# A change to a kernel

A Trainium2 kernel in Tile for eight cores. Each change is traced through the code before it is run; then its result is given, and at the end why.

## The inputs

From the reference program:

~~~python
kernel_name = 'mk_flamingo_gated_d1_seqx_r8_37eb9a'
~~~

The reference program's inputs, by name, type and shape, before any split over the cores:

~~~text
x: bfloat16 [8, 100, 128]
ctx_512: bfloat16 [8, 1444, 64]
g_xattn: bfloat16 [1]
g_ffn: bfloat16 [1]
L0_xattn_Wq: bfloat16 [128, 1024]
L0_xattn_Wk: bfloat16 [64, 1024]
L0_xattn_Wv: bfloat16 [64, 1024]
L0_xattn_Wo: bfloat16 [1024, 128]
L0_xattn_bo: bfloat16 [128]
L0_ffn_w_gate: bfloat16 [352, 128]
L0_ffn_w_up: bfloat16 [352, 128]
L0_ffn_w_down: bfloat16 [128, 352]
~~~

## The kernel

This version passes the check below. Lines that stand in the diff are not repeated here, as marked.

~~~python
# ... lines 1 to 299 stand in the diff
~~~

## The check

Each version is built for the chip and then run in the instruction-level simulator with its race detector on. The run must end, and the outputs must be finite and agree with the reference within bounds. A version can fail by a data race, a semaphore race, a deadlock, NaN or inf, wrong values, a read of memory that it has not written, or a refusal by the build. The simulator fills memory that was never written with NaN and refuses most reads of bytes that still belong to an earlier tile. Tile gives a tile its slot at its first write; tiles of one tag take their slots in the order in which the code first writes them, while other ready work may be reordered; a deadlock over slots is found when the kernel is built.

## Change 1, to the kernel above

~~~diff
--- before.py
+++ after.py
@@ -1,299 +1,407 @@
+import math
 from concourse import bass, mybir
 from concourse.masks import make_identity
 F32 = mybir.dt.float32
 BF16 = mybir.dt.bfloat16
 F16 = mybir.dt.float16
 I32 = mybir.dt.int32
-U16 = mybir.dt.uint16
 ALU = mybir.AluOpType
 ACT = mybir.ActivationFunctionType
 AX = mybir.AxisListType
+ET = mybir.EngineType
 NB, N, D = 8, 100, 128
 M, C = 1444, 64
 MT, MR = 11, 36
 IF = 352
+IS = IF // 8
+ALL = ("core_a", "core_b", "hbm")
 def input_shard_spec():
     return {
-        "x": (("core_a", "core_b", "hbm"), None, None),
-        "ctx_512": (("core_a", "core_b", "hbm"), None, None),
+        "x": (ALL, None, None),
+        "ctx_512": (ALL, None, None),
+        "L0_ffn_w_gate": (ALL, None),
+        "L0_ffn_w_up": (ALL, None),
     }
+def b3(ap):
+    return ap.rearrange("p (b k) -> p b k", k=16)
 def kernel(tc, ins, outs):
     nc = tc.nc
     out = outs[0]
     x, ctx = ins["x"], ins["ctx_512"]
-    def quant(pool, src_ap, rows, nblk, dst_ap, name, tie, rstd=None):
-        w = nblk * 16
-        v3 = lambda ap: ap.rearrange("p (b k) -> p b k", k=16)
-        amax = pool.tile([128, nblk], F32, name=name + "_am")
-        nc.vector.tensor_reduce(out=amax[:rows], in_=v3(src_ap), axis=AX.X, op=ALU.max, apply_absolute_value=True)
-        sc = pool.tile([128, nblk], F32, name=name + "_sc")
-        if rstd is not None:
-            am2 = pool.tile([128, nblk], F32, name=name + "_am2")
-            nc.vector.tensor_scalar(out=am2[:rows], in0=amax[:rows], scalar1=rstd, scalar2=1.0 / 6.0, op0=ALU.mult, op1=ALU.mult)
-            nc.vector.tensor_scalar(out=sc[:rows], in0=am2[:rows], scalar1=1e-12, scalar2=None, op0=ALU.max)
-        else:
-            nc.vector.tensor_scalar(out=sc[:rows], in0=amax[:rows], scalar1=1.0 / 6.0, scalar2=1e-12, op0=ALU.mult, op1=ALU.max)
-        rs = pool.tile([128, nblk], F32, name=name + "_rs")
-        nc.vector.reciprocal(out=rs[:rows], in_=sc[:rows])
-        if tie:
-            nc.vector.tensor_scalar(out=rs[:rows], in0=rs[:rows], scalar1=1.0 - 2.0**-15, scalar2=None, op0=ALU.mult)
-        xn = pool.tile([128, w], F32, name=name + "_xn")
-        rb = rs[:rows].unsqueeze(2).to_broadcast([rows, nblk, 16])
-        if rstd is not None:
-            nc.vector.scalar_tensor_tensor(out=v3(xn[:rows]), in0=v3(src_ap), scalar=rstd, in1=rb, op0=ALU.mult, op1=ALU.mult)
-        else:
-            nc.vector.tensor_tensor(out=v3(xn[:rows]), in0=v3(src_ap), in1=rb, op=ALU.mult)
-        mg = pool.tile([128, w], BF16, name=name + "_mg")
-        ex = pool.tile([128, w], I32, name=name + "_ex")
-        nc.vector.tensor_scalar(out=ex[:rows], in0=xn[:rows].bitcast(I32), scalar1=0x7F800000, scalar2=None, op0=ALU.bitwise_and)
-        nc.vector.tensor_scalar(out=mg[:rows], in0=ex[:rows].bitcast(F32), scalar1=96.0, scalar2=96.0, op0=ALU.mult, op1=ALU.max)
-        t = pool.tile([128, w], BF16, name=name + "_t")
-        nc.vector.tensor_tensor(out=t[:rows], in0=xn[:rows], in1=mg[:rows], op=ALU.add)
-        q = pool.tile([128, w], BF16, name=name + "_q")
-        nc.vector.tensor_tensor(out=q[:rows], in0=t[:rows], in1=mg[:rows], op=ALU.subtract)
-        sb = sc[:rows].unsqueeze(2).to_broadcast([rows, nblk, 16])
-        nc.vector.tensor_tensor(out=v3(dst_ap), in0=v3(q[:rows]), in1=sb, op=ALU.mult)
+    V, S, G, T = nc.vector, nc.scalar, nc.gpsimd, nc.tensor
     with (
         tc.sbuf_pool(name="cst", bufs=1) as cp,
         tc.sbuf_pool(name="wrk", bufs=2) as wp,
-        tc.sbuf_pool(name="att", bufs=3) as ap_,
         tc.psum_pool(name="ps", bufs=1) as pp,
+        tc.manual_schedule(engines={ET.PE, ET.DVE, ET.Activation, ET.Pool, ET.SP}),
     ):
-        nc.scalar.preload_act_table_set("natural_log_exp_and_others")
-        x_sb = cp.tile([N, D], BF16, name="x_sb")
+        def sb(shape, dt, name):
+            return cp.tile(shape, dt, name=name)
+        def ms(shape, dt, name):
+            return pp.tile(shape, dt, name=name, tag="ms", bufs=2)
+        x_sb = sb([N, D], BF16, "x_sb")
+        ctx_c = sb([128, MT, C], BF16, "ctx_c")
+        wq = sb([128, 1024], BF16, "wq")
+        wk = sb([64, 1024], BF16, "wk")
+        wv = sb([64, 1024], BF16, "wv")
+        wo = sb([128, 8, D], BF16, "wo")
+        tl = sb([128, C + 1], BF16, "tl")
+        wgu = sb([2 * IS, D], BF16, "wgu")
+        wd = sb([128, IF], BF16, "wd")
+        gb = sb([128, 2], BF16, "gb")
+        bo = sb([N, D], BF16, "bo")
+        warm = sb([128, 512], BF16, "warm")
         nc.sync.dma_start(out=x_sb[:], in_=x[0])
-        ctx_c = cp.tile([128, MT, C], BF16, name="ctx_c")
-        nc.scalar.dma_start(out=ctx_c[:], in_=ctx[0, 0 : 128 * MT, :].rearrange("(p t) c -> p t c", t=MT))
-        wq_sb = cp.tile([128, 1024], BF16, name="wq_sb")
-        nc.sync.dma_start(out=wq_sb[:], in_=ins["L0_xattn_Wq"][:, :])
-        wkv_sb = cp.tile([128, 1024], BF16, name="wkv_sb")
-        nc.gpsimd.dma_start(out=wkv_sb[0:64, :], in_=ins["L0_xattn_Wk"][:, :])
-        nc.scalar.dma_start(out=wkv_sb[64:128, :], in_=ins["L0_xattn_Wv"][:, :])
-        tl = cp.tile([128, 2, C + 1], BF16, name="tl")
-        nc.vector.memset(tl[:], 0.0)
-        nc.vector.memset(tl[0:MR, 0, C : C + 1], 1.0)
-        nc.vector.memset(tl[64 : 64 + MR, 1, C : C + 1], 1.0)
-        nc.sync.dma_start(out=tl[0:MR, 0, 0:C], in_=ctx[0, 128 * MT : M, :])
-        nc.sync.dma_start(out=tl[64 : 64 + MR, 1, 0:C], in_=ctx[0, 128 * MT : M, :])
-        wo_sb = cp.tile([128, 8, D], BF16, name="wo_sb")
-        nc.sync.dma_start(out=wo_sb[:], in_=ins["L0_xattn_Wo"].rearrange("(p d) e -> d p e", d=128))
-        wgu = cp.tile([88, 2, 4, D], BF16, name="wgu")
-        nc.sync.dma_start(out=wgu[:, 0], in_=ins["L0_ffn_w_gate"].rearrange("(p t) k -> p t k", t=4))
-        nc.sync.dma_start(out=wgu[:, 1], in_=ins["L0_ffn_w_up"].rearrange("(p t) k -> p t k", t=4))
-        wd = cp.tile([128, IF], BF16, name="wd")
+        S.dma_start(out=wq[:, 0:256], in_=ins["L0_xattn_Wq"][:, 0:256])
+        V.memset(warm[:], 0.0)
+        V.memset(tl[:], 0.0)
+        V.memset(tl[0:MR, C : C + 1], 1.0)
+        V.memset(tl[64 : 64 + MR, C : C + 1], 1.0)
+        nc.sync.dma_start(out=ctx_c[:], in_=ctx[0, 0 : 128 * MT, :].rearrange("(p t) c -> p t c", t=MT))
+        S.dma_start(out=wk[:, :], in_=ins["L0_xattn_Wk"][:, :])
+        S.preload_act_table_set("natural_log_exp_and_others")
+        nc.sync.dma_start(out=wq[:, 256:1024], in_=ins["L0_xattn_Wq"][:, 256:1024])
+        nc.sync.dma_start(out=tl[0:MR, 0:C], in_=ctx[0, 128 * MT : M, :])
+        nc.sync.dma_start(out=tl[64 : 64 + MR, 0:C], in_=ctx[0, 128 * MT : M, :])
+        ident = sb([128, 128], BF16, "ident")
+        make_identity(nc, ident[:])
+        ident16 = sb([128, 128], F16, "ident16")
+        G.tensor_copy(out=ident16[:], in_=ident[:])
+        cst = sb([128, 3], F32, "cst")
+        G.memset(cst[:, 0:1], 1e-5)
+        G.memset(cst[:, 1:2], math.log(1e-12))
+        G.dma_start(out=wgu[0:IS], in_=ins["L0_ffn_w_gate"][:, :])
+        G.dma_start(out=wgu[IS : 2 * IS], in_=ins["L0_ffn_w_up"][:, :])
+        nc.sync.dma_start(out=wv[:], in_=ins["L0_xattn_Wv"][:, :])
+        nc.sync.dma_start(out=wo[:], in_=ins["L0_xattn_Wo"].rearrange("(p d) e -> d p e", d=128))
         nc.sync.dma_start(out=wd[:], in_=ins["L0_ffn_w_down"][:, :])
-        gb = cp.tile([128, 2], BF16, name="gb")
-        nc.gpsimd.dma_start(out=gb[:, 0:1], in_=ins["g_xattn"][:].partition_broadcast(128))
-        nc.gpsimd.dma_start(out=gb[:, 1:2], in_=ins["g_ffn"][:].partition_broadcast(128))
-        bo_b = cp.tile([N, D], BF16, name="bo_b")
-        nc.gpsimd.dma_start(out=bo_b[:], in_=ins["L0_xattn_bo"][:].partition_broadcast(N))
-        ident = cp.tile([128, 128], BF16, name="ident")
-        make_identity(nc, ident[:])
-        ident32 = cp.tile([128, 128], F32, name="ident32")
-        nc.gpsimd.tensor_copy(out=ident32[:], in_=ident[:])
-        ident16 = cp.tile([128, 128], F16, name="ident16")
-        nc.gpsimd.tensor_copy(out=ident16[:], in_=ident[:])
-        wk_bd = cp.tile([128, 8, 128], BF16, name="wk_bd")
-        nc.gpsimd.memset(wk_bd[:], 0.0)
-        wv_bd = cp.tile([128, 8, 128], BF16, name="wv_bd")
-        nc.gpsimd.memset(wv_bd[:], 0.0)
-        ctxT = cp.tile([128, MT + 1, 128], F16, name="ctxT")
-        nc.gpsimd.memset(ctxT[64:128], 0.0)
-        nc.gpsimd.memset(ctxT[0:64, MT, :], 0.0)
-        qt = cp.tile([128, 4, 400], F16, name="qt")
-        nc.gpsimd.memset(qt[64:128], 0.0)
-        ctxa = cp.tile([128, MT, C + 1], BF16, name="ctxa")
-        nc.gpsimd.memset(ctxa[:, :, C : C + 1], 1.0)
+        ctxT = sb([128, 7, 128], BF16, "ctxT")
+        G.memset(ctxT[64:128, 5:7, :], 0.0)
+        ctxa = sb([128, MT, C + 1], BF16, "ctxa")
+        G.memset(ctxa[:, :, C : C + 1], 1.0)
+        G.tensor_copy(out=ctxa[:, :, 0:C], in_=ctx_c[:])
+        NAT = 6
+        ats = [sb([128, 832], BF16, f"at{k}") for k in range(NAT)]
+        for k in range(NAT):
+            G.memset(ats[k][:, 600:832], 0.0)
+        G.dma_start(out=gb[:, 0:1], in_=ins["g_xattn"][:].partition_broadcast(128))
+        G.dma_start(out=gb[:, 1:2], in_=ins["g_ffn"][:].partition_broadcast(128))
+        G.dma_start(out=bo[:], in_=ins["L0_xattn_bo"][:].partition_broadcast(N))
+        wv_bd = sb([128, 8, 128], BF16, "wv_bd")
+        G.memset(wv_bd[:], 0.0)
+        ident32 = sb([128, 128], F32, "ident32")
+        G.tensor_copy(out=ident32[:], in_=ident[:])
+        wps = ms([128, 512], F32, "wps")
+        for _ in range(6):
+            T.matmul(wps[:], warm[:, 0:128], warm[:], start=True, stop=True)
         def ln_stats(src, name):
             st = wp.tile([N, 6], F32, name=name + "_st")
-            nc.vector.bn_stats(out=st[:], in_=src)
+            V.bn_stats(out=st[:], in_=src)
             mv = wp.tile([N, 2], F32, name=name + "_mv")
-            nc.vector.bn_aggr(out=mv[:], in_=st[:])
-            ve = wp.tile([N, 1], F32, name=name + "_ve")
-            nc.vector.tensor_scalar(out=ve[:], in0=mv[:, 1:2], scalar1=1e-5, scalar2=None, op0=ALU.add)
+            V.bn_aggr(out=mv[:], in_=st[:])
             ln = wp.tile([N, 1], F32, name=name + "_ln")
-            nc.scalar.activation(out=ln[:], in_=ve[:], func=ACT.Ln)
-            rstd = wp.tile([N, 1], F32, name=name + "_rs")
-            nc.scalar.activation(out=rstd[:], in_=ln[:], func=ACT.Exp, scale=-0.5)
-            return mv, rstd
-        mv1, rstd1 = ln_stats(x_sb[:], "l1")
-        xl = cp.tile([N, D], F16, name="xl")
-        nc.vector.tensor_scalar(out=xl[:], in0=x_sb[:], scalar1=mv1[:, 0:1], scalar2=rstd1[:], op0=ALU.subtract, op1=ALU.mult)
-        xlT_p = pp.tile([128, N], F16, name="xlT_p", tag="ms", bufs=1)
-        nc.tensor.transpose(xlT_p[:], xl[:], ident16[0:N, 0:N])
-        xlT = cp.tile([128, N], F16, name="xlT")
-        nc.scalar.copy(out=xlT[:], in_=xlT_p[:])
-        wqT = cp.tile([128, 8, 128], BF16, name="wqT")
-        mm = cp.tile([128, 8, 128], F16, name="mm")
-        wq_v = wq_sb[:].rearrange("p (q j e) -> p q j e", q=4, j=2)
-        wkv_v = wkv_sb[:].rearrange("p (q j e) -> p q j e", q=4, j=2)
-        def prep(q):
-            tp = pp.tile([128, 4, 128], BF16, name="tp", tag="pv", bufs=2)
+            S.activation(out=ln[:], in_=mv[:, 1:2], func=ACT.Ln, bias=cst[0:N, 0:1])
+            return mv, ln
+        mv1, ln1 = ln_stats(x_sb[:], "l1")
+        rstd1 = wp.tile([N, 1], F32, name="rstd1")
+        S.activation(out=rstd1[:], in_=ln1[:], func=ACT.Exp, scale=-0.5)
+        xl = sb([N, D], F16, "xl")
+        V.tensor_scalar(out=xl[:], in0=x_sb[:], scalar1=mv1[:, 0:1], scalar2=rstd1[:], op0=ALU.subtract, op1=ALU.mult)
+        wkT = sb([128, 8, 2, C], BF16, "wkT")
+        qt = sb([128, 4, 400], F16, "qt")
+        xlT = sb([128, N], F16, "xlT")
+        st = {}
+        def wk_tr(p0, p1):
+            t = ms([128, 8, C], BF16, "wktp")
+            for p in range(p0, p1):
+                T.transpose(t[:, p - p0, :], wk[:, 128 * p : 128 * p + 128], ident[0:64, 0:64])
+            st["wkt"] = t
+        def wk_ev(p0, p1, cpy):
+            n = p1 - p0
+            cpy(out=wkT[:, p0:p1], in_=st["wkt"][:, 0:n, :].unsqueeze(2).to_broadcast([128, n, 2, C]))
+        def q_mm(q):
+            t = ms([128, 2, N], F32, "qmp")
             for j in range(2):
-                nc.tensor.transpose(tp[:, j, :], wq_v[:, q, j], ident[:])
+                T.matmul(t[:, j, :], wq[:, 256 * q + 128 * j : 256 * q + 128 * j + 128], xlT[:], start=True, stop=True)
+            st["qmp"] = t
+        def q_ev(q, cpy):
+            qT = wp.tile([128, 2, N], F16, name="qT")
+            cpy(out=qT[:], in_=st["qmp"][:])
+            st["qT"] = qT
+        def qt_mm(q):
+            ab = [ms([128, 2, N], F32, "qpa"), ms([128, 2, N], F32, "qpb")]
             for j in range(2):
-                nc.tensor.transpose(tp[:, 2 + j, :], wkv_v[:, q, j], ident[:])
-            s = slice(2 * q, 2 * q + 2)
-            nc.vector.tensor_copy(out=wk_bd[0:64, s, 0:64], in_=tp[0:64, 2:4, 0:64])
-            nc.scalar.copy(out=wqT[:, s], in_=tp[:, 0:2])
-            nc.vector.tensor_copy(out=wk_bd[64:128, s, 64:128], in_=tp[64:128, 2:4, 0:64])
-            nc.vector.tensor_copy(out=wv_bd[0:64, s, 0:64], in_=tp[0:64, 2:4, 64:128])
-            nc.vector.tensor_copy(out=wv_bd[64:128, s, 64:128], in_=tp[64:128, 2:4, 64:128])
-            mp = pp.tile([128, 2, 128], F32, name="mp", tag="pv", bufs=2)
+                for r in range(2):
+                    sl = slice(64 * r, 64 * r + 64)
+                    T.matmul(
+                        ab[r][:, j, :], wkT[sl, 2 * q + j].rearrange("p two c -> p (two c)"), st["qT"][sl, j, :],
+                        start=True, stop=True,
+                    )
+            st["qp"] = ab
+        def qt_ev(q, cpys):
+            dst = qt[:, q, :].rearrange("p (j r n) -> p j r n", j=2, r=2)
+            for r in range(2):
+                cpys[r](out=dst[:, :, r, :], in_=st["qp"][r][:])
+        vcopy, scopy = V.tensor_copy, S.copy
+        wk_tr(0, 2)
+        cpp = pp.tile([128, 5, 128], BF16, name="cpp", tag="sc", bufs=2)
+        wk_ev(0, 2, scopy)
+        xlT_p = ms([128, N], F16, "xlT_p")
+        T.transpose(xlT_p[:], xl[:], ident16[0:N, 0:N])
+        vcopy(out=xlT[:], in_=xlT_p[:])
+        for g in range(5):
+            T.transpose(cpp[:, g, :], ctx_c[:, 2 * g : 2 * g + 2, :].rearrange("p t c -> p (t c)"), ident[:])
+        scopy(out=ctxT[:, 0:2, :], in_=cpp[:, 0:2, :])
+        q_mm(0)
+        q_ev(0, vcopy)
+        qt_mm(0)
+        qt_ev(0, (vcopy, scopy))
+        def ctx_rest():
+            c2 = pp.tile([128, 2, 128], BF16, name="c2", tag="sc", bufs=2)
+            T.transpose(c2[0:64, 0, :], ctx_c[:, 10, :], ident[:])
+            T.transpose(c2[0:64, 1, 0:MR], tl[0:MR, 0:C], ident[0:MR, 0:MR])
+            vcopy(out=ctxT[:, 2:5, :], in_=cpp[:, 2:5, :])
+            vcopy(out=ctxT[0:64, 5, :], in_=c2[0:64, 0, :])
+            vcopy(out=ctxT[64:128, 5, 0:MR], in_=c2[0:64, 1, 0:MR])
+            vcopy(out=ctxT[64:128, 6, 64 : 64 + MR], in_=c2[0:64, 1, 0:MR])
+        ctx_rest()
+        NG = 6
+        def score(i):
+            q, g = divmod(i, NG)
+            sc = pp.tile([128, 1024], F32, name="sc", tag="sc", bufs=2)
+            T.matmul(sc[:, 112:512], ctxT[0:64, g, :], qt[0:64, q, :], start=True, stop=True)
+            if g < 5:
+                w = 400
+                T.matmul(sc[:, 512:912], ctxT[64:128, g, :], qt[64:128, q, :], start=True, stop=True)
+            else:
+                w = 200
+                T.matmul(sc[:, 512:712], ctxT[64:128, 5, :], qt[64:128, q, 0:200], start=True, stop=False)
+                T.matmul(sc[:, 512:712], ctxT[64:128, 6, :], qt[64:128, q, 200:400], start=False, stop=True)
+            S.activation(out=ats[i % NAT][:, 0 : 400 + w], in_=sc[:, 112 : 512 + w], func=ACT.Exp, scale=0.125)
+        pv = {}
+        def pvmm(i):
+            q, g = divmod(i, NG)
+            at = ats[i % NAT]
+            if g == 0:
+                pv[q] = [pp.tile([128, 4, C + 1], F32, name=f"pv{r}", tag=f"pv{r}", bufs=1) for r in range(2)]
+            for u in range(2):
+                t = 2 * g + u
+                for h in range(4):
+                    for r in range(2):
+                        sl = slice(64 * r, 64 * r + 64)
+                        if t < MT:
+                            o = u * 400 + h * N
+                            rhs = ctxa[sl, t, :]
+                        else:
+                            if h // 2 != r:
+                                continue
+                            o = 400 + (h % 2) * N
+                            rhs = tl[sl, :]
+                        T.matmul(
+                            pv[q][r][:, h, :], at[sl, o : o + 128], rhs, start=t == 0 and h == 0, stop=t >= MT - 1,
+                            skip_group_check=True,
+                        )
+        xacc = [sb([N, D], F32, f"xacc{k}") for k in range(5)]
+        wvo = sb([128, 8, D], F32, "wvo")
+        tg = sb([128, 2], F32, "tg")
+        def fin_a(q):
+            sB = wp.tile([N, 4, C + 1], F32, name="sB")
+            vcopy(out=sB[:], in_=pv[q][1][0:N])
+            s = wp.tile([N, 4, C + 1], F32, name="s")
+            V.tensor_tensor(out=s[:], in0=pv[q][0][0:N], in1=sB[:], op=ALU.add)
+            rec = wp.tile([N, 4, 1], F32, name="rec")
+            V.reciprocal(out=rec[:], in_=s[:, :, C : C + 1])
+            on = wp.tile([N, 4, C], F32, name="on")
+            V.tensor_tensor(out=on[:], in0=s[:, :, 0:C], in1=rec[:].to_broadcast([N, 4, C]), op=ALU.mult)
+            st["on"] = on
+        def fin_b(q):
+            otp = ms([128, 2, N], F32, "otp")
             for j in range(2):
-                nc.tensor.matmul(mp[:, j, :], wqT[:, 2 * q + j, :], wk_bd[:, 2 * q + j, :], start=True, stop=True)
-            nc.vector.tensor_copy(
-                out=mm[:, s].rearrange("p j (two c) -> p two j c", two=2),
-                in_=mp[:].rearrange("p two (j c) -> p two j c", j=2),
-            )
-            qp = pp.tile([128, 2, N], F32, name="qp", tag="pv", bufs=2)
+                T.transpose(otp[:, j, :], st["on"][:, 2 * j : 2 * j + 2].rearrange("p h c -> p (h c)"), ident32[0:N, 0:N])
+            ot = wp.tile([128, 2, N], F32, name="ot")
+            vcopy(out=ot[:], in_=otp[:])
+            st["ot"] = ot
+        def fin_c(q):
+            acc = ms([N, D], F32, "acc")
             for j in range(2):
-                nc.tensor.matmul(qp[:, j, :], mm[:, 2 * q + j, :], xlT[:], start=True, stop=True)
-            nc.vector.tensor_copy(out=qt[:, q, 0:200], in_=qp[:].rearrange("p j n -> p (j n)"))
-            nc.scalar.copy(out=qt[0:64, q, 200:400], in_=qp[64:128].rearrange("p j n -> p (j n)"))
-        def ctx_prep(t0, t1):
-            cpp = pp.tile([64, 8, 128], BF16, name="cpp", tag="sc", bufs=2)
-            for t in range(t0, t1):
-                nc.tensor.transpose(cpp[:, t - t0, :], ctx_c[:, t, :], ident[:])
-            nc.scalar.copy(out=ctxT[0:64, t0:t1, :], in_=cpp[:, 0 : t1 - t0, :])
-        ctx_prep(0, 2)
-        prep(0)
-        ctx_prep(2, 8)
-        ctx_prep(8, MT)
-        nc.vector.tensor_copy(out=ctxa[:, :, 0:C], in_=ctx_c[:])
-        tlp = pp.tile([128, 2, 128], BF16, name="tlp", tag="ms", bufs=1)
-        nc.tensor.transpose(tlp[0:64, 0, 0:MR], tl[0:MR, 0, 0:C], ident[0:MR, 0:MR])
-        nc.vector.tensor_copy(out=ctxT[0:64, MT, 0:MR], in_=tlp[0:64, 0, 0:MR])
-        nc.vector.tensor_copy(out=ctxT[64:128, MT, 64 : 64 + MR], in_=tlp[0:64, 0, 0:MR])
-        acc = pp.tile([N, D], F32, name="acc", tag="acc", bufs=1)
-        wvo = cp.tile([128, 8, D], F32, name="wvo")
-        groups = [(0, 1), (2, 3), (4, 5), (6, 7), (8, 9), (10, 11)]
-        def score(q, g):
-            sc = pp.tile([128, 1024], F32, name="sc", tag="sc", bufs=2)
-            a, b = g
-            nc.tensor.matmul(sc[:, 112:512], ctxT[:, a, :], qt[:, q, :], start=True, stop=True)
-            w = 200 if b == MT else 400
-            nc.tensor.matmul(sc[:, 512 : 512 + w], ctxT[:, b, :], qt[:, q, 0:w], start=True, stop=True)
-            at = ap_.tile([128, 800], BF16, name="at", tag="at")
-            nc.scalar.activation(out=at[:, 0 : 400 + w], in_=sc[:, 112 : 512 + w], func=ACT.Exp, scale=0.125)
-            return at
-        def pvmm(pv, q, g, at):
-            for u, t in enumerate(g):
-                for h in range(4):
-                    first = t == 0 and h == 0
-                    if t < MT:
-                        lhs, rhs = at[:, u * 400 + h * N : u * 400 + h * N + N], ctxa[:, t, :]
-                    else:
-                        lhs, rhs = at[:, 400 + (h % 2) * N : 400 + (h % 2) * N + N], tl[:, h // 2, :]
-                    nc.tensor.matmul(pv[:, h, :], lhs, rhs, start=first, stop=t == MT, skip_group_check=True)
-        def finish(q, pv):
-            rec = wp.tile([N, 4, 1], F32, name="rec")
-            nc.vector.reciprocal(out=rec[:], in_=pv[:, :, C : C + 1])
-            on = wp.tile([N, 4, C], F32, name="on")
-            nc.vector.tensor_tensor(
-                out=on[:], in0=pv[:, :, 0:C], in1=rec[:].to_broadcast([N, 4, C]), op=ALU.mult
-            )
-            otp = pp.tile([128, 2, N], F32, name="otp", tag="ms", bufs=1)
-            for j in range(2):
-                nc.tensor.transpose(otp[:, j, :], on[:, 2 * j : 2 * j + 2].rearrange("p h c -> p (h c)"), ident32[0:N, 0:N])
-            ot = wp.tile([128, 2, N], F32, name="ot")
-            nc.vector.tensor_copy(out=ot[:], in_=otp[:])
-            for j in range(2):
-                nc.tensor.matmul(
-                    acc[:], ot[:, j, :], wvo[:, 2 * q + j, :], start=q == 0 and j == 0, stop=q == 3 and j == 1,
-                    skip_group_check=True,
-                )
-        def side(i):
-            if i in (0, 1, 2):
-                prep(i + 1)
-            if i == 3:
-                for hf in range(2):
-                    wvp = pp.tile([128, 4, D], F32, name="wvp", tag="ms", bufs=1)
-                    for k in range(4):
-                        p = 4 * hf + k
-                        nc.tensor.matmul(wvp[:, k, :], wv_bd[:, p, :], wo_sb[:, p, :], start=True, stop=True)
-                    nc.vector.tensor_copy(out=wvo[:, 4 * hf : 4 * hf + 4, :], in_=wvp[:])
-        seq = [(q, g) for q in range(4) for g in groups]
-        pvs = {}
-        prev = None
-        for i, (q, g) in enumerate(seq):
-            at = score(q, g)
-            side(i)
-            if g[0] == 0:
-                pvs[q] = pp.tile([N, 4, C + 1], F32, name="pv", tag="pv", bufs=2)
-            if prev is not None:
-                pq, pg, pat = prev
-                pvmm(pvs[pq], pq, pg, pat)
-                if pg[1] == MT:
-                    finish(pq, pvs[pq])
-            prev = (q, g, at)
-            if i == 5:
-                wguq = cp.tile([88, 2, 4, D], F16, name="wguq")
-                quant(cp, wgu[:].rearrange("p a t k -> p (a t k)"), 88, 64, wguq[:].rearrange("p a t k -> p (a t k)"), "wg", True)
-                wdq = cp.tile([128, IF], BF16, name="wdq")
-                quant(cp, wd[:], 128, 22, wdq[:], "wd", True)
-                tg = cp.tile([128, 2], F32, name="tg")
-                e2 = cp.tile([128, 2], F32, name="e2")
-                nc.scalar.activation(out=e2[:], in_=gb[:], func=ACT.Exp, scale=2.0)
-                nc.vector.tensor_scalar(out=e2[:], in0=e2[:], scalar1=1.0, scalar2=None, op0=ALU.add)
-                nc.vector.reciprocal(out=e2[:], in_=e2[:])
-                nc.vector.tensor_scalar(out=tg[:], in0=e2[:], scalar1=-2.0, scalar2=1.0, op0=ALU.mult, op1=ALU.add)
-                xb = cp.tile([N, D], F32, name="xb")
-                nc.vector.scalar_tensor_tensor(out=xb[:], in0=bo_b[:], scalar=tg[0:N, 0:1], in1=x_sb[:], op0=ALU.mult, op1=ALU.add)
-            if i == 14:
-                wguT = cp.tile([128, 2, 88, 4], F16, name="wguT")
-                for a in range(2):
-                    wtp = pp.tile([128, 4, 88], F16, name="wtp", tag="ms", bufs=1)
-                    for t in range(4):
-                        nc.tensor.transpose(wtp[:, t, :], wguq[:, a, t, :], ident16[0:88, 0:88])
-                    nc.vector.tensor_copy(out=wguT[:, a].rearrange("k p t -> k t p"), in_=wtp[:])
-                wdT = cp.tile([128, 3, 128], BF16, name="wdT")
-                wdp = pp.tile([128, 3, 128], BF16, name="wdp", tag="ms", bufs=1)
-                for k in range(3):
-                    w = min(128, IF - 128 * k)
-                    nc.tensor.transpose(wdp[0:w, k, :], wdq[:, 128 * k : 128 * k + w], ident[:])
-                nc.vector.tensor_copy(out=wdT[:, 0:2], in_=wdp[:, 0:2])
-                nc.vector.tensor_copy(out=wdT[0:96, 2], in_=wdp[0:96, 2])
-        pq, pg, pat = prev
-        pvmm(pvs[pq], pq, pg, pat)
-        finish(pq, pvs[pq])
-        x1 = cp.tile([N, D], F32, name="x1")
-        nc.vector.scalar_tensor_tensor(out=x1[:], in0=acc[:], scalar=tg[0:N, 0:1], in1=xb[:], op0=ALU.mult, op1=ALU.add)
-        mv2, rstd2 = ln_stats(x1[:], "l2")
-        xc = cp.tile([N, D], F32, name="xc")
-        nc.vector.tensor_scalar(out=xc[:], in0=x1[:], scalar1=mv2[:, 0:1], scalar2=None, op0=ALU.subtract)
-        xq = cp.tile([N, D], F16, name="xq")
-        quant(cp, xc[:], N, 8, xq[:], "xq", False, rstd=rstd2[:])
-        xqp = pp.tile([128, N], F16, name="xqp", tag="ms", bufs=1)
-        nc.tensor.transpose(xqp[:], xq[:], ident16[0:N, 0:N])
-        xqT = cp.tile([128, N], F16, name="xqT")
-        nc.vector.tensor_copy(out=xqT[:], in_=xqp[:])
-        gp = pp.tile([N, IF], F32, name="gp", tag="pv", bufs=2)
-        nc.tensor.matmul(gp[:], xqT[:], wguT[:, 0].rearrange("k p t -> k (p t)"), start=True, stop=True)
-        up = pp.tile([N, IF], F32, name="up", tag="pv", bufs=2)
-        nc.tensor.matmul(up[:], xqT[:], wguT[:, 1].rearrange("k p t -> k (p t)"), start=True, stop=True)
-        sg = cp.tile([N, IF], F32, name="sg")
-        nc.scalar.activation(out=sg[:], in_=gp[:], func=ACT.Silu)
-        hh = cp.tile([N, IF], F32, name="hh")
-        nc.vector.tensor_tensor(out=hh[:], in0=sg[:], in1=up[:], op=ALU.mult)
-        hq = cp.tile([N, IF], BF16, name="hq")
-        quant(cp, hh[:], N, 22, hq[:], "hq", False)
-        hp = pp.tile([128, 3, N], BF16, name="hp", tag="ms", bufs=1)
-        for k in range(3):
-            w = min(128, IF - 128 * k)
-            nc.tensor.transpose(hp[0:w, k, :], hq[:, 128 * k : 128 * k + w], ident[0:N, 0:N])
-        hT = cp.tile([128, 3, N], BF16, name="hT")
-        nc.vector.tensor_copy(out=hT[:, 0:2], in_=hp[:, 0:2])
-        nc.scalar.copy(out=hT[0:96, 2], in_=hp[0:96, 2])
-        dp = pp.tile([N, D], F32, name="dp", tag="acc", bufs=1)
-        for k in range(3):
-            w = min(128, IF - 128 * k)
-            nc.tensor.matmul(dp[:], hT[0:w, k, :], wdT[0:w, k, :], start=k == 0, stop=k == 2)
-        mine = cp.tile([N, D], BF16, name="mine")
-        nc.vector.scalar_tensor_tensor(out=mine[:], in0=dp[:], scalar=tg[0:N, 1:2], in1=x1[:], op0=ALU.mult, op1=ALU.add)
-        every = cp.tile([N, NB, D], BF16, name="every")
-        with tc.collective(replica_groups=[list(range(8))], shared_outs=[every[:]], sems=1) as cc:
-            (recv,) = cc.sems
-            inc = cc.remote_dma_broadcast_einops(every[:], mine[:], remote_sem=recv, repeat="R p f -> S p R f")
-            cc.wait_inc(recv, inc, acquire=[every[:]])
+                T.matmul(acc[:], st["ot"][:, j, :], wvo[:, 2 * q + j, :], start=j == 0, stop=j == 1)
+            V.scalar_tensor_tensor(out=xacc[q + 1][:], in0=acc[:], scalar=tg[0:N, 0:1], in1=xacc[q][:], op0=ALU.mult, op1=ALU.add)
+        def wv_tr():
+            t = ms([128, 8, C], BF16, "wvtp")
+            for p in range(8):
+                T.transpose(t[:, p, :], wv[:, 128 * p : 128 * p + 128], ident[0:64, 0:64])
+            vcopy(out=wv_bd[0:64, :, 0:C], in_=t[0:64])
+            vcopy(out=wv_bd[64:128, :, C : 2 * C], in_=t[64:128])
+        def wvo_mm(hf):
+            t = ms([128, 4, D], F32, "wvp")
+            for k in range(4):
+                T.matmul(t[:, k, :], wv_bd[:, 4 * hf + k, :], wo[:, 4 * hf + k, :], start=True, stop=True)
+            vcopy(out=wvo[:, 4 * hf : 4 * hf + 4, :], in_=t[:])
+        def gates():
+            e2 = sb([128, 2], F32, "e2")
+            S.activation(out=e2[:], in_=gb[:], func=ACT.Exp, scale=2.0)
+            e3 = sb([128, 2], F32, "e3")
+            V.tensor_scalar(out=e3[:], in0=e2[:], scalar1=1.0, scalar2=None, op0=ALU.add)
+            e4 = sb([128, 2], F32, "e4")
+            V.reciprocal(out=e4[:], in_=e3[:])
+            V.tensor_scalar(out=tg[:], in0=e4[:], scalar1=-2.0, scalar2=1.0, op0=ALU.mult, op1=ALU.add)
+            V.scalar_tensor_tensor(out=xacc[0][:], in0=bo[:], scalar=tg[0:N, 0:1], in1=x_sb[:], op0=ALU.mult, op1=ALU.add)
+        def wquant(src, rows, nblk, dst, nm):
+            w = nblk * 16
+            am, sc, rs, rt = (sb([128, nblk], F32, nm + k) for k in ("am", "sc", "rs", "rt"))
+            xn = sb([128, w], F32, nm + "xn")
+            ex = sb([128, w], I32, nm + "ex")
+            mg, t, qq = (sb([128, w], BF16, nm + k) for k in ("_mg", "_t", "_qq"))
+            R = slice(0, rows)
+            yield V.tensor_reduce(out=am[R], in_=b3(src), axis=AX.X, op=ALU.max, apply_absolute_value=True)
+            yield V.tensor_scalar(out=sc[R], in0=am[R], scalar1=1.0 / 6.0, scalar2=1e-12, op0=ALU.mult, op1=ALU.max)
+            yield V.reciprocal(out=rs[R], in_=sc[R])
+            yield V.tensor_scalar(out=rt[R], in0=rs[R], scalar1=1.0 - 2.0**-15, scalar2=None, op0=ALU.mult)
+            yield G.tensor_tensor(out=b3(xn[R]), in0=b3(src), in1=rt[R].unsqueeze(2).to_broadcast([rows, nblk, 16]), op=ALU.mult)
+            yield V.tensor_scalar(out=ex[R], in0=xn[R].bitcast(I32), scalar1=0x7F800000, scalar2=None, op0=ALU.bitwise_and)
+            yield V.tensor_scalar(out=mg[R], in0=ex[R].bitcast(F32), scalar1=96.0, scalar2=96.0, op0=ALU.mult, op1=ALU.max)
+            yield V.tensor_tensor(out=t[R], in0=xn[R], in1=mg[R], op=ALU.add)
+            yield V.tensor_tensor(out=qq[R], in0=t[R], in1=mg[R], op=ALU.subtract)
+            yield G.tensor_tensor(out=b3(dst), in0=b3(qq[R]), in1=sc[R].unsqueeze(2).to_broadcast([rows, nblk, 16]), op=ALU.mult)
+        wguq = sb([2 * IS, D], F16, "wguq")
+        wdq = sb([128, IF], BF16, "wdq")
+        wguT = sb([128, 2 * IS], F16, "wguT")
+        wall = sb([128, NB, 2 * IS], F16, "wall")
+        wdT = sb([128, 4, D], BF16, "wdT")
+        qg = wquant(wgu[:], 2 * IS, 8, wguq[:], "wg")
+        qd = wquant(wd[:], 128, 22, wdq[:], "wd")
+        CH = [(0, 96), (96, 96), (192, 80), (272, 80)]
+        def wgu_tr():
+            t = ms([128, 2 * IS], F16, "wgtp")
+            T.transpose(t[:], wguq[:], ident16[0 : 2 * IS, 0 : 2 * IS])
+            vcopy(out=wguT[:], in_=t[:])
+        def wd_tr():
+            t = ms([128, 4, D], BF16, "wdtp")
+            for k, (o, w) in enumerate(CH):
+                T.transpose(t[0:w, k, :], wdq[:, o : o + w], ident[:])
+            vcopy(out=wdT[0:96, 0:2], in_=t[0:96, 0:2])
+            vcopy(out=wdT[0:80, 2:4], in_=t[0:80, 2:4])
+        mine = sb([N, D], BF16, "mine")
+        every = sb([N, NB, D], BF16, "every")
+        with tc.collective(replica_groups=[list(range(8))], shared_outs=[wall[:], every[:]], sems=2) as cc:
+            s_w, s_o = cc.sems
+            inc = {}
+            def wsend():
+                inc["w"] = cc.remote_dma_broadcast_einops(wall[:], wguT[:], remote_sem=s_w, repeat="R p f -> S p R f")
+                cc.wait_inc(s_w, inc["w"], acquire=[wall[:]])
+            tasks = {}
+            def at_it(i, *fs):
+                tasks.setdefault(i, []).extend(fs)
+            at_it(0, lambda: wk_tr(2, 8))
+            at_it(1, lambda: wk_ev(2, 8, vcopy), lambda: q_mm(1), lambda: q_ev(1, vcopy))
+            at_it(2, lambda: qt_mm(1), lambda: qt_ev(1, (vcopy, vcopy)))
+            for q in (2, 3):
+                at_it(6 * q - 8, lambda q=q: q_mm(q), lambda q=q: q_ev(q, vcopy))
+                at_it(6 * q - 6, lambda q=q: qt_mm(q), lambda q=q: qt_ev(q, (vcopy, vcopy)))
+            at_it(3, gates)
+            at_it(4, wv_tr)
+            at_it(5, lambda: wvo_mm(0))
+            at_it(6, lambda: wvo_mm(1))
+            for k in range(10):
+                at_it(3 + k, lambda: next(qg), lambda: next(qd))
+            at_it(14, wgu_tr, wsend)
+            at_it(16, wd_tr)
+            pend = []
+            NI = 4 * NG
+            finq = {}
+            def run_fin(i):
+                for fn in finq.pop(i, []):
+                    fn()
+            i = 0
+            while i < NI or pend or finq:
+                if i < NI:
+                    score(i)
+                    pend.append(i)
+                n = 0
+                while pend and n < 2:
+                    k = pend[0]
+                    lag = 3 if k % NG == 0 and k else 1
+                    if i < k + lag:
+                        break
+                    pvmm(pend.pop(0))
+                    n += 1
+                    if k % NG == NG - 1:
+                        q = k // NG
+                        fin_a(q)
+                        d = 2 if q < 3 else 0
+                        finq.setdefault(i + d, []).append(lambda q=q: fin_b(q))
+                        finq.setdefault(i + 2 * d, []).append(lambda q=q: fin_c(q))
+                run_fin(i)
+                for f in tasks.pop(i, []):
+                    f()
+                i += 1
+            x1 = xacc[4]
+            mv2, ln2 = ln_stats(x1[:], "l2")
+            c12 = wp.tile([N, 1], F32, name="c12")
+            S.activation(out=c12[:], in_=ln2[:], func=ACT.Exp, scale=0.5, bias=cst[0:N, 1:2])
+            rstd2 = wp.tile([N, 1], F32, name="rstd2")
+            S.activation(out=rstd2[:], in_=ln2[:], func=ACT.Exp, scale=-0.5)
+            S.preload_act_table_set("silu_and_others")
+            def aquant(src, nblk, dst, nm, clamp, rstd):
+                w = nblk * 16
+                am, sc, rs = (sb([N, nblk], F32, nm + k) for k in ("am", "sc", "rs"))
+                xn = sb([N, w], F32, nm + "xn")
+                ex = sb([N, w], I32, nm + "ex")
+                mg, t, qq = (sb([N, w], BF16, nm + k) for k in ("_mg", "_t", "_qq"))
+                bc = lambda a: a.unsqueeze(2).to_broadcast([N, nblk, 16])
+                yield V.tensor_reduce(out=am[:], in_=b3(src), axis=AX.X, op=ALU.max, apply_absolute_value=True)
+                yield V.tensor_scalar(out=sc[:], in0=am[:], scalar1=1.0 / 6.0, scalar2=clamp, op0=ALU.mult, op1=ALU.max)
+                yield V.reciprocal(out=rs[:], in_=sc[:])
+                yield V.tensor_tensor(out=b3(xn[:]), in0=b3(src), in1=bc(rs[:]), op=ALU.mult)
+                s2 = sc
+                if rstd is not None:
+                    s2 = sb([N, nblk], F32, nm + "s2")
+                    V.tensor_scalar(out=s2[:], in0=sc[:], scalar1=rstd, scalar2=None, op0=ALU.mult)
+                yield V.tensor_scalar(out=ex[:], in0=xn[:].bitcast(I32), scalar1=0x7F800000, scalar2=None, op0=ALU.bitwise_and)
+                yield V.tensor_scalar(out=mg[:], in0=ex[:].bitcast(F32), scalar1=96.0, scalar2=96.0, op0=ALU.mult, op1=ALU.max)
+                yield V.tensor_tensor(out=t[:], in0=xn[:], in1=mg[:], op=ALU.add)
+                yield V.tensor_tensor(out=qq[:], in0=t[:], in1=mg[:], op=ALU.subtract)
+                yield V.tensor_tensor(out=b3(dst), in0=b3(qq[:]), in1=bc(s2[:]), op=ALU.mult)
+            xc = sb([N, D], F32, "xc")
+            V.tensor_scalar(out=xc[:], in0=x1[:], scalar1=mv2[:, 0:1], scalar2=None, op0=ALU.subtract)
+            xq = sb([N, D], F16, "xq")
+            for _ in aquant(xc[:], 8, xq[:], "xq", c12[:], rstd2[:]):
+                pass
+            xqp = ms([128, N], F16, "xqp")
+            T.transpose(xqp[:], xq[:], ident16[0:N, 0:N])
+            xqT = sb([128, N], F16, "xqT")
+            vcopy(out=xqT[:], in_=xqp[:])
+            HV = [(0, 192), (192, 160)]
+            hq = sb([N, IF], BF16, "hq")
+            hT = sb([128, 4, N], BF16, "hT")
+            hh = sb([N, IF], F32, "hh")
+            sg = sb([N, IF], F32, "sg")
+            wgv = wall[:, :, 0:IS]
+            wuv = wall[:, :, IS : 2 * IS]
+            def rcols(v, k):
+                return v[:, 4 * k : 4 * k + 4, :]
+            gpa = [pp.tile([N, 4, IS], F32, name=f"gp{k}", tag=f"pv{k}", bufs=1) for k in range(2)]
+            upa = [ms([N, 4, IS], F32, f"up{k}") for k in range(2)]
+            for k in range(2):
+                T.matmul(gpa[k][:], xqT[:], rcols(wgv, k), start=True, stop=True)
+                T.matmul(upa[k][:], xqT[:], rcols(wuv, k), start=True, stop=True)
+            for k in range(2):
+                o = slice(176 * k, 176 * k + 176)
+                S.activation(out=sg[:, o], in_=gpa[k][:].rearrange("p r j -> p (r j)"), func=ACT.Silu)
+                V.tensor_tensor(out=hh[:, o], in0=sg[:, o], in1=upa[k][:].rearrange("p r j -> p (r j)"), op=ALU.mult)
+            gens = [aquant(hh[:, o : o + w], w // 16, hq[:, o : o + w], f"h{k}", 1e-12, None) for k, (o, w) in enumerate(HV)]
+            for _ in range(9):
+                for gen in gens:
+                    next(gen)
+            hp = [pp.tile([128, 2, N], BF16, name=f"hp{k}", tag="sc", bufs=2) for k in range(2)]
+            for k, (o, w) in enumerate(CH):
+                T.transpose(hp[k // 2][0:w, k % 2, :], hq[:, o : o + w], ident[0:N, 0:N])
+            vcopy(out=hT[0:96, 0:2], in_=hp[0][0:96])
+            scopy(out=hT[0:80, 2:4], in_=hp[1][0:80])
+            dp = ms([N, D], F32, "dp")
+            for k, (o, w) in enumerate(CH):
+                T.matmul(dp[:], hT[0:w, k, :], wdT[0:w, k, :], start=k == 0, stop=k == 3)
+            V.scalar_tensor_tensor(out=mine[:], in0=dp[:], scalar=tg[0:N, 1:2], in1=x1[:], op0=ALU.mult, op1=ALU.add)
+            inc["o"] = cc.remote_dma_broadcast_einops(every[:], mine[:], remote_sem=s_o, repeat="R p f -> S p R f")
+            cc.wait_inc(s_o, inc["o"], acquire=[every[:]])
         nc.sync.dma_start(out=out.rearrange("r p f -> p r f"), in_=every[:])
~~~

### Trace

1. The hunks, in order.
   - `input_shard_spec` now shards the gate and up weights, so each core holds 44 rows.
   - The pools lose `att`. PSUM tags become `ms` (2), `sc` (2), `pv0` and `pv1` (1 each). `manual_schedule` covers five engines.
   - Loads, memsets and six warm matmuls into `wps`.
   - The q path: `wkT` duplicated over `two`, `qT`, and `qt` on all 128 partitions.
   - Scores are row-tiled into two banks. Six persistent `ats` tiles replace the rotating `at`.
   - `pvmm` splits K into halves, one bank for each half.
   - The finish is split into three parts, and weight quantisation becomes generators.
   - `wall` is gathered on `s_w`, and `every` on `s_o`.
   - The tail is rewritten with chunks of 96, 96, 80 and 80.

2. PSUM space. `sc` is [128,1024] F32, which is 4 KiB or two banks, and two buffers make four. `ms` peaks at 512 F32, one bank, so two. `pv0` and `pv1` take one each. The sum is 8, exactly the banks the Trainium skill's PSUM page gives. SBUF holds no tile above a few KiB per partition, so its sum is skipped.

3. Could `ms` deadlock with two slots under a fixed order? `wps` takes slot 0 and has no reader, so it frees after its matmuls. `wktp` takes slot 1 and `wk_ev(0, 2, scopy)` follows. Then `xlT_p`, `qmp`, `qpa` and `qpb` each have their copies written before a third tile is needed. The one tile held across an iteration is `wk_tr(2, 8)` at i=0, and `wk_ev(2, 8, vcopy)` is the first task at i=1, before `q_mm(1)`. At i=4, `qmp` is copied before `wvtp`. At the end `up0` and `up1` hold both slots, and `dp` follows the multiplies that read them. No cycle arises.

4. `sc`: `cpp` and `c2` take both slots. The first score needs the `cpp` slot, whose last reader, `vcopy(out=ctxT[:, 2:5, :]...)`, stands earlier in `ctx_rest`. This closes.

5. Are two row tiles ever writing one bank at once? `sc[:, 112:512]` comes from rows 0:64 in bank 0, and `sc[:, 512:912]` from rows 64:128 in bank 1. In g=5 both accumulating matmuls use rows 64:128. `qpa` and `qpb` separate r=0 and r=1, as do `pv0` and `pv1`, tail included. In `c2`, a K=128 transpose precedes a K=36 one; both include row 0, so they are not disjoint row tiles. Chunks of 96 and 80 rows both exceed 64 and start at row 0. The skill's warning about different row tiles is met by these placements.

6. Accumulation bits. `start=t == 0 and h == 0` is the first write in each `pv` bank. It covers 128 output partitions, so all four quadrants are cleared, and the other heads then find clear bits and overwrite. The r=0 and r=1 groups sit in different banks. The tail adds with no start flag. The partial `sc` group in g=5 covers the same 200 columns. Correct.

7. Are reads of `ats` always written? The widest read is o=700 to 828, below 832. Columns 600:832 are zeroed, and g<5 writes 0:800. Because NAT equals NG, `ats[5]` always holds g=5, written to 600; its last tail read is 500:628, ending in zeros. Outputs 100:127 of `pv` are surplus, and only `[0:N]` is read.

8. Is an `ats` tile overwritten early? pvmm(0) runs at i=1 and pvmm(5) at i=6. pvmm(6) has lag 3 and runs at i=9 with 7; 8 and 9 run at 10. score(12) reuses `ats[0]` after pvmm(6). `pv[1]` first writes at i=9, after `fin_a(0)` at i=6. At i=24 pvmm(23) and all three finish parts run, since d=0.

9. Head layout. `qt` is viewed as (j r n), so the head is 2j+r. `wkT` rows 64r hold that head, and the doubled 128 columns give `qt` on both halves. Tail scores put heads 0 and 1 in rows 0:36 through slot 5, and heads 2 and 3 in rows 64:100 through slot 6. Other rows are exp(0)=1 but meet zero rows in `tl`. `h // 2 != r` selects the matching half. Tile 10 uses `ctxT[0:64, 5]`. The sum `pv[0]+pv[1]` covers every row once.

10. Readiness: q=1 needs `qt` at i=6 and gets it at 2; q=2 needs it at 12 and gets it at 6; q=3 needs it at 18 and gets it at 12. `wvo` is complete at i=6 and first used at i=10. `gates` writes `tg` and `xacc[0]` at 3.

11. Generators: `wquant` has ten yields, stepped for k=0..9 at i=3..12, and `wgu_tr` is at 14. `aquant` without rstd has nine yields, matched by `range(9)`, so the write of `hq` is issued. With rstd the `for` exhausts it.

12. Operands. `fin_a` first copies one bank to `sB`, so each add has one PSUM input. Pool touches only SBUF. Transpose outputs match their input dtypes, with even counts. `wq` (BF16) times `xlT` (F16), like `ctxT` times `qt`, mixes two 16-bit types; the Trainium skill does not say this is refused. Mixed immediate and pointer scalars are in `scalar2=clamp`.

13. Numbers. `c12` is exp(0.5·ln(var+eps)+ln 1e-12) = 1e-12/rstd. So max(am/6, c12)·rstd equals the old scale, and `xn` is unchanged apart from rounding. BF16 `ctxT` is exact for BF16 input. Scores are unclamped as before.

14. The gather. `wguT` [128,88] goes to `wall` [128,8,88] with the same pattern as `mine` to `every`. Rank r's 44 rows land at column 44r+j, matching `wd`'s order. `s_w` and `s_o` are separate, each with one wait. `wait_inc` is issued after that core's own send, so no core waits on an unsent peer. The matmuls reading `wall` follow its acquire, and each destination has its own bytes.

15. Forecast. No fault was followed to failure. The riskiest new access is the row-tiled `pvmm` into shared accumulators, closed by `pv[q][r]` giving each row half its own bank. Remaining doubt lies with builder behaviour for mixed 16-bit operands and the manual order around the collective. A pass is expected.

Verdict before the run: it passes the check (chance of passing: 77 in 100).

### Result

The version passed the check.

## Why change 1 passed

A near version deadlocked:

~~~text
concourse.bass_interp.DeadlockException: Deadlock detected!
Tile wdq_230 (needed by I-621, InstTensorTensor from kernel.py::265) is waiting for a slot of tag 'wdq' (without tag= or offset=, a tile's tag is its name) of pool 'cst' (bufs=1); all of that tag's slots are held by wdq_352.
If the tiles on a line above must be live at the same time, raise bufs= for their tag or give some of them another tag.
Core 0, ins I-638, InstRemoteDMABroadcastHostgenTriggerAnt from kernel.py::290 deadlocked waiting for instruction I-621, InstTensorTensor from kernel.py::265 to start in instruction I-638
[cut]
~~~

From that version to this one:

~~~diff
--- before.py
+++ after.py
@@ -252,5 +252,5 @@
             xn = sb([128, w], F32, nm + "xn")
             ex = sb([128, w], I32, nm + "ex")
-            mg, t, qq = (sb([128, w], BF16, nm + k) for k in ("mg", "t", "q"))
+            mg, t, qq = (sb([128, w], BF16, nm + k) for k in ("_mg", "_t", "_qq"))
             R = slice(0, rows)
             yield V.tensor_reduce(out=am[R], in_=b3(src), axis=AX.X, op=ALU.max, apply_absolute_value=True)
@@ -348,5 +348,5 @@
                 xn = sb([N, w], F32, nm + "xn")
                 ex = sb([N, w], I32, nm + "ex")
-                mg, t, qq = (sb([N, w], BF16, nm + k) for k in ("mg", "t", "q"))
+                mg, t, qq = (sb([N, w], BF16, nm + k) for k in ("_mg", "_t", "_qq"))
                 bc = lambda a: a.unsqueeze(2).to_broadcast([N, nblk, 16])
                 yield V.tensor_reduce(out=am[:], in_=b3(src), axis=AX.X, op=ALU.max, apply_absolute_value=True)
~~~

The near version broke on a tile name inside `wquant`. `sb` calls `cp.tile(shape, dt, name=name)` without `tag=`, and `cst` has `bufs=1`. By the message, a tile's tag is then its name, so two tiles of one name share one slot.

In the near version `nm + k` with `nm` = "wd" and `k` = "q" gives "wdq". That is also the name in `wdq = sb([128, IF], BF16, "wdq")`. The scratch tile `qq` is written first, by the subtract, and takes the slot. The next step, `G.tensor_tensor(out=b3(dst), in0=b3(qq[R]), ...)`, reads `qq` and makes the first write of the destination. The destination needs the slot, and `qq` cannot release it until that same instruction has read it. The message shows this: `wdq_230`, needed by I-621, an InstTensorTensor, waits while `wdq_352` holds the slot. The broadcast I-638 then waits for I-621, likely through queue order.

The passing version builds "wd_qq", a tag of its own, so `wdq` has a free slot. "wgq" for the other weights collided with nothing, since their destination is "wguq". In `aquant` the old names "xqq", "h0q" and "h1q" matched no printed name either, so that rename removed no collision.

On a chip. No chip run of this version is shown, and a pass in the simulator leaves that open.

The trace in hindsight. The forecast was right, but the deciding place was not examined. Steps 3 and 4 tested only the PSUM tags `ms` and `sc` for slot deadlock, and step 11 counted the yields without forming the names that `nm + k` builds in `cst`. Step 15 names `pvmm` as the riskiest access; the near run broke elsewhere.

Step 14 is false at "so no core waits on an unsent peer". `cc.wait_inc` by default executes nothing; the matmuls reading `wall` wait for 16 on `s_w`, 2 from each of eight senders, so they do wait for a peer that has not sent yet.

Steps 12 and 15 left open the mixed 16-bit operands and the manual order around the collective; the pass settles both for the build and simulator only.

To carry over. When a change builds tile names from a prefix and suffix in a `bufs=1` pool without `tag=`, write out every resulting name and look for one already used, above all where one instruction reads one such tile and first writes the other.
